# A change to a kernel

A Trainium2 kernel in raw Bass. Each change is traced through the code before it is run; then its result is given, and at the end why.

## The inputs

From the reference program:

~~~python
kernel_name = 'mk_rec_standalone_d1_rec_r8_043d27'
~~~

The reference program's inputs, by name, type and shape:

~~~text
r_numerical_input: float32 [2048, 13]
r_categorical_input: int32 [2048, 26]
L0_rec_emb_tables: float32 [26, 6250, 90]
L0_rec_cross_alphas: float32 [3, 2353]
L0_rec_cross_bias: float32 [3, 2353]
L0_rec_w1: float32 [1024, 2353]
L0_rec_b1: float32 [1024]
L0_rec_g1: float32 [1024]
L0_rec_be1: float32 [1024]
L0_rec_w2: float32 [512, 1024]
L0_rec_b2: float32 [512]
L0_rec_g2: float32 [512]
L0_rec_be2: float32 [512]
L0_rec_w3: float32 [256, 512]
L0_rec_b3: float32 [256]
L0_rec_bn_g: float32 [2609]
L0_rec_bn_b: float32 [2609]
L0_rec_wf: float32 [1, 2609]
L0_rec_bf: float32 [1]
~~~

## The kernel

This version passes the check below. Parts that the changes do not touch are left out, as marked.

~~~python
def wide_cross_mlp(nc, cat, num, table, vec, const, w1t, w2t, w3t, catl, w3n, out):
    from contextlib import ExitStack
    import concourse.bass as bass
    from concourse import mybir
    f32, f16, bf16, i32 = mybir.dt.float32, mybir.dt.float16, mybir.dt.bfloat16, mybir.dt.int32
    ALU = mybir.AluOpType
    ACT = mybir.ActivationFunctionType
    AX = mybir.AxisListType
    PT = 128
    NT, V, E = table.shape
    B, NUM = num.shape
    D = NT * E + NUM
    TILES = B // PT
    C = 2 * PT
    CHUNKS = B // C
    KT = -(-D // PT)
    DP = KT * PT
    LAST = D - (KT - 1) * PT
    TWIN = PT // 2
    assert LAST <= TWIN
    L1, L2, L3 = w1t.shape[2], w2t.shape[2], w3t.shape[2]
    M1, M2, M3 = L1 // PT, L2 // PT, L3 // PT
    NB = 512
    N2 = B // NB
    TB = NB // PT
    GK = NB // PT
    GROUPS = -(-KT // GK)
    YK = NB // C
    YBLOCKS = -(-KT // YK)
    NA = NT - 3
    assert NA * E >= (GROUPS - 1) * GK * PT
    SLOTS = 6
    ROW_TILES = range(3, TILES, 4)
    LOADS = 16
    assert min(ROW_TILES) >= 2
    SHIFT = 4
    BN = 6
    EPS = 1e-05
    ROOM = 14
    TINY = 2.0 ** -100
    BIAS = 127 << 22
    OVER = (191 + ROOM) << 23
    EXPONENT = 0x7F800000
    SEEN1 = TILES // 2
    SEEN2 = N2 // 2
    HELD = 4
    READS = TILES - HELD
    BACK = HELD - 2
    assert M1 * PT == 2 * NB and TB * M1 * PT <= 2 * DP
    num_rows = num.rearrange("(p t) c -> p t c", p=PT)
    table_rows = table.rearrange("a b c -> (a b) c")
    x_spill = nc.dram_tensor("x_spill", (READS * PT, D), f32).ap()
    xt_spill = nc.dram_tensor("xt_spill", (BACK, PT, 2 * KT * PT), f16).ap()
    ay_spill = nc.dram_tensor("ay_spill", (KT, PT), f32).ap()
    h_spill = nc.dram_tensor("h_spill", (TILES, PT, 2 * M1 * PT), f16).ap()
    ctx = ExitStack()
    with ctx:
        def sb(name, shape, dt=f32):
            return ctx.enter_context(nc.sbuf_tensor(name, shape, dt))
        def pb(name, shape):
            return ctx.enter_context(nc.psum_tensor(name, shape, f32))
        def sem(name):
            return ctx.enter_context(nc.semaphore(name))
        W1_WORDS = KT * L1
        HW = M1 * PT
        STAGE = 4 * HW
        arena = sb("arena", [PT, W1_WORDS + STAGE])
        assert SHIFT * L1 <= STAGE
        def words(lo, n):
            return arena[:, lo:lo + n]
        w1 = words(0, W1_WORDS).bitcast(f16).rearrange("p (k s m) -> p k s m", k=KT, s=2)
        w1_raw = words(SHIFT * L1, W1_WORDS).rearrange("p (k m) -> p k m", k=KT)
# ... lines 73 to 76 left out
        xT = [xT_sb[:, j * DP:(j + 1) * DP].bitcast(f16).rearrange("p (s k r) -> p s k r", s=2, k=KT) for j in range(2)]
        nat = sb("nat", [PT, SLOTS, DP])
        squares_sb = sb("squares_sb", [PT, (D + 1) // 2])
        squares = squares_sb[:, :].bitcast(bf16)[:, 0:D]
        spread = sb("spread", [PT, 2, 2, C])
        w2_raw = sb("w2_raw", [PT, M1, L2])
        w2 = nat[:, 4:6, :].rearrange("p s f -> p (s f)")[:, 0:M1 * L2].bitcast(f16).rearrange(
            "p (k s m) -> p k s m", k=M1, s=2)
        assert M1 * L2 <= 2 * DP
        raw_f, wrap_f = (nat[:, SLOTS - 1, j * TILES * NT:(j + 1) * TILES * NT].rearrange(
            "p (t f) -> p t f", t=TILES) for j in range(2))
        raw = raw_f.bitcast(i32)
        ixf = nat[:, SLOTS - 1, 2 * TILES * NT:3 * TILES * NT].rearrange("p (t f) -> p t f", t=TILES)
        HBLOCK = TB * HW
        h1_place = [nat[:, 0:2, :].rearrange("p s f -> p (s f)")[:, 0:HBLOCK],
                    *(words(j * HBLOCK, HBLOCK) for j in range(N2 - 1))]
        h1b = [place.bitcast(f16).rearrange("p (t s k r) -> p t s k r", t=TB, s=2, k=M1) for place in h1_place]
        AT = (N2 - 1) * HBLOCK
        H2W = M2 * NB
        h2f = [words(AT + q * H2W, H2W).rearrange("p (m r) -> p m r", m=M2) for q in range(2)]
        AT += 2 * H2W
        w3_raw = words(AT + H2W, M2 * L3).rearrange("p (k m) -> p k m", k=M2)
        assert AT + H2W + M2 * L3 <= W1_WORDS and 2 * H2W <= STAGE and N2 == 4
        h2_place = [words(AT, H2W), words(W1_WORDS, H2W), words(W1_WORDS + H2W, H2W), words(HBLOCK, H2W)]
        h2p = [place.bitcast(f16).rearrange("p (s m r) -> p s m r", s=2, m=M2) for place in h2_place]
        w3 = squares_sb[:, 0:M2 * L3].bitcast(f16).rearrange("p (k s m) -> p k s m", k=M2, s=2)
        WN = M3 * L2
        w3o = words(2 * HBLOCK, WN)
        w3o_rest = words(2 * HBLOCK + WN, WN)
        w3o_p = [words(2 * HBLOCK + 2 * WN + i * WN // 2, WN // 2).bitcast(bf16).rearrange("p (m k) -> p m k", m=M3)
                 for i in range(3)]
        assert 4 * WN <= HBLOCK
        a_row = nat[:, 0, :]
        read_slots = [w2_raw[:, :, :].rearrange("p k m -> p (k m)")[:, 0:D], nat[:, 1, 0:D], words(0, D)]
        held = [*(nat[:, 2 + i, :].bitcast(f16).rearrange("p (s k r) -> p s k r", s=2, k=KT) for i in range(BACK)), *xT]
        late = sb("late", [PT, (M2 + M3) * N2 * BN])
        h2_stats = late[:, 0:M2 * N2 * BN].rearrange("p (m i) -> p m i", m=M2)
        h3_stats = late[:, M2 * N2 * BN:].rearrange("p (m i) -> p m i", m=M3)
        row_index = late[0:TILES, 0:PT].bitcast(i32)
        row_raw, row_f, row_wrap = (nat[0:TILES, SLOTS - 1, 3 * TILES * NT + j * PT:3 * TILES * NT + (j + 1) * PT]
                                    for j in range(3))
        row_raw = row_raw.bitcast(i32)
        vec_sb = sb("vec_sb", [PT, vec.shape[1]])
        const_sb = sb("const_sb", [PT, const.shape[1]])
        ident = const_sb[:, 0:PT]
        table_base = const_sb[:, PT:PT + NT]
        ones = sb("ones", [PT, PT])
        index = sb("index", [PT, TILES, NT], i32)
        part1 = sb("part1", [PT, 4])
        cc = sb("cc", [PT, 3])
# ... lines 127 to 189 left out
        def take(n):
            at[0] += n
            return vec_sb[:, at[0] - n:at[0]]
        alpha = take(3 * KT).rearrange("p (k i) -> p k i", i=3)
        b0, b1x, b2x = take(KT), take(KT), take(KT)
# ... lines 195 to 214 left out
        s_dve = sem("s_dve")
        s_index, s_rowix = sem("s_index"), sem("s_rowix")
        s_rows = [sem(f"s_rows{s}") for s in range(SLOTS)]
        s_pad = sem("s_pad")
        s_gath, s_rest_in = [sem(f"s_gath{s}") for s in range(SLOTS)], [sem(f"s_rest_in{s}") for s in range(SLOTS)]
# ... lines 220 to 228 left out
        s_rownum, s_bcast, s_spread = sem("s_rownum"), sem("s_bcast"), sem("s_spread")
        s_times, s_yfill, s_yfree = sem("s_times"), sem("s_yfill"), sem("s_yfree")
        s_ystep, s_park = sem("s_ystep"), sem("s_park")
        s_xtout, s_xtin = [sem(f"s_xtout{j}") for j in range(2)], [sem(f"s_xtin{i}") for i in range(BACK)]
# ... lines 233 to 262 left out
        STEPS = KT * M1
        SUM_H_AT, DOTS_AT, SPREAD_AT, SUM_W2_AT, SUM_2_AT = 27, 33, 110, 60, 40
        Y_EVEN, Y_ODD, Y_OWN = {50: 2, 62: 3, 84: 4, 98: 5, 112: 6, 126: 7}, {40: 8, 86: 9}, {138: 0, 145: 1}
        Y_LAST = {118: 0, 140: 1}
        Y_SECOND = {(0, 1): 7, (0, 5): 8, (1, 1): 9}
        SHIFT2_AT = 110
        TURN_AT, TURN_OWN = {118: 0, 120: 1}, {1: 2, 5: 3, 13: 4}
        SUM_X_AT = 136
        EARLY = M1 - 3
        FIN_AT = 12
        LAYER = [(m, k) for g in ([0, 1], [2], [3], [4]) for m in range(2) for h in g
                 for k in range(GK * h, min(KT, GK * (h + 1)))]
        LAYER += [(m, k) for m in range(2, M1) for k in range(KT)]
        assert len(LAYER) == STEPS and GROUPS == 5
        def width(g):
            return min(GK, KT - GK * g)
        def place(t):
            return (t // 2) % 2, t % 2
        def turned(t):
            return YBLOCKS * (t // 2 + 1)
        start_banks = [*tp, *yb, side]
        def tp_bank(t, g):
            return start_banks[g] if t == 0 else tp[(t + g) % 2]
        def acc_bank(t, m):
            if t == 0:
                return acc[m // TB][:, (m % TB) * PT:(m % TB + 1) * PT]
            return acc[m % 2][:, 0:PT]
        def landed(t):
            return 16 * NA * (t // SLOTS + 1)
        def rest_landed(t):
            return sum(16 * (NT - NA - (u in ROW_TILES)) for u in range(t % SLOTS, t + 1, SLOTS))
        def rows_landed(t):
            return sum(16 * PT for u in range(t % SLOTS, t + 1, SLOTS) if u in ROW_TILES)
        @block.sync
        def _(sp):
            sp.dma_start(raw[:, 0:1, :], cat[:, 0:1, :]).then_inc(s_raw[0], 16)
            sp.dma_start(const_sb[:, :], const).then_inc(s_const, 16)
            sp.dma_start(raw[:, 1:TILES, :], cat[:, 1:TILES, :]).then_inc(s_raw[1], 16)
            sp.dma_start(row_raw, catl).then_inc(s_raw[1], 16)
            sp.dma_start(vec_sb[:, :], vec).then_inc(s_vec, 16)
            for j in range(-(-KT // SHIFT)):
                k = slice(j * SHIFT, min(KT, (j + 1) * SHIFT))
                sp.dma_start(w1_raw[:, k, :], w1t[:, k, :]).then_inc(s_w1[j], 16)
            sp.dma_start(w2_raw[:, :, :], w2t).then_inc(s_w2, 16)
            def numerical(t):
                s = t % SLOTS
                sp.dma_start(nat[:, s, NT * E:D], num_rows[:, t, :]).then_inc(s_num[s], 16)
            def single_rows(t, place):
                u = next((u for u in ROW_TILES if 0 < u - t <= 3), None)
                if u is None or LOADS * (3 * (t + 3 - u) + place) >= PT:
                    return
                i = LOADS * (3 * (t + 3 - u) + place)
                if i == 0:
                    if u < SLOTS:
                        sp.wait_ge(s_rowix, 1)
                    else:
                        sp.wait_ge(s_yfill, turned(u - SLOTS))
                _, at_rows = nc.values_load_multi_w_load_instructions(
                    row_index[u:u + 1, i:i + LOADS], engines=[mybir.EngineType.SP], min_val=(NT - 1) * V,
                    max_val=NT * V - 1, skip_runtime_bounds_check_because="VectorE has clamped them")
                for r, row in enumerate(at_rows):
                    sp.dma_start(nat[i + r:i + r + 1, u % SLOTS, (NT - 1) * E:NT * E],
                                 table_rows[bass.ds(row, 1), :]).then_inc(s_rows[u % SLOTS], 16)
            def spill(t):
                s = t % SLOTS
                sp.wait_ge(s_gath[s], landed(t))
                sp.wait_ge(s_rest_in[s], rest_landed(t))
                if t in ROW_TILES:
                    sp.wait_ge(s_rows[s], rows_landed(t))
                sp.wait_ge(s_num[s], 16 * (t // SLOTS + 1))
                sp.dma_start(x_spill[t * PT:(t + 1) * PT, :], nat[:, s, 0:D]).then_inc(s_spill[s], 16)
            def turned_out(t):
                sp.wait_ge(s_lo, GROUPS * (t + 1))
                sp.dma_start(xt_spill[t - READS, :, :], xT_sb[:, (t % 2) * DP:(t % 2 + 1) * DP].bitcast(f16)).then_inc(s_xtout[t % 2], 16)
            def turned_in(i):
                sp.dma_start(nat[:, 2 + i, :].bitcast(f16), xt_spill[i, :, :]).then_inc(s_xtin[i], 16)
            def h_out(t):
                sp.wait_ge(s_hlo, 2 * (t + 1))
                sp.dma_start(h_spill[t, :, :], hp[t % 2].rearrange("p s m r -> p (s m r)")).then_inc(s_hout[t % 2], 16)
            def h_in(j):
                for q in range(2):
                    sp.wait_ge(s_hout[q], 16 * (TB // 2) * (j + 1))
                sp.dma_start(h1b[j].rearrange("p t s k r -> p t (s k r)"),
                             h_spill[TB * j:TB * (j + 1), :, :].rearrange("t p n -> p t n")).then_inc(s_h1in[j], 16)
            def x_in(i):
                sp.dma_start(read_slots[i % 3], x_spill[i * PT:(i + 1) * PT, :]).then_inc(s_xin[i % 3], 16)
            sp.wait_ge(s_pad, 1)
            for t in range(SLOTS):
                numerical(t)
            for t in range(TILES):
# ... lines 353 to 356 left out
                if SLOTS <= u < TILES:
                    sp.wait_ge(s_yfill, turned(u - SLOTS))
                    numerical(u)
                single_rows(t, 1)
# ... lines 361 to 364 left out
                single_rows(t, 2)
            sp.wait_ge(s_yfill, turned(TILES - 3))
            h_in(0)
            sp.wait_ge(s_acc, M1 * TILES)
# ... lines 369 to 376 left out
            x_in(1)
            sp.wait_ge(s_yfill, turned(TILES - 1))
            for i in range(2):
                sp.wait_ge(s_xtout[i % 2], 16 * (BACK // 2))
# ... lines 381 to 398 left out
        def _(pool):
            nc.gpsimd.memset(nat[:, :, NT * E:DP], 0.0).then_inc(s_pad, 1)
            pool.wait_ge(s_index, 1)
            for t in range(TILES):
# ... lines 403 to 405 left out
                if t >= SLOTS:
                    pool.wait_ge(s_yfill, turned(t - SLOTS))
                for f in range(NT - 1 if t in ROW_TILES else NT):
                    nc.gpsimd.indirect_dma_start(
                        nat[:, s, f * E:(f + 1) * E], None, table_rows,
                        bass.IndirectOffsetOnAxis(ap=index[:, t, f:f + 1], axis=0),
                    ).then_inc(s_gath[s] if f < NA else s_rest_in[s], 16)
            for j in range(N2):
                for m in range(M2):
# ... lines 415 to 423 left out
        def _(act):
            def sum_squares(t, part):
                s = t % SLOTS
                f = slice(0, NA * E) if part == 0 else slice(NA * E, D)
                if part == 0:
                    act.wait_ge(s_gath[s], landed(t))
                else:
                    act.wait_ge(s_rest_in[s], rest_landed(t))
                    if t in ROW_TILES:
                        act.wait_ge(s_rows[s], rows_landed(t))
                    act.wait_ge(s_num[s], 16 * (t // SLOTS + 1))
                    twin = (KT - 1) * PT + TWIN
                    nc.scalar.copy(nat[:, s, twin:twin + LAST], nat[:, s, D - LAST:D])
                nc.scalar.activation(squares[:, f], nat[:, s, f], ACT.Square,
                                     accum_out=mx_x[:, t % 2, part:part + 1]).then_inc(s_askx, 1)
            def upper(t, g):
                p, j = place(t)
                if g == 0:
                    act.wait_ge(s_scale, t + 1)
                    if t >= 2:
                        act.wait_ge(s_acc, M1 * (t - 1))
                        if t - 2 >= READS:
                            act.wait_ge(s_xtout[t % 2], 16 * ((t - READS) // 2))
                act.wait_ge(s_tp, GROUPS * t + g + 1)
                n = width(g)
                nc.scalar.activation(xT[j][:, 0, GK * g:GK * g + n, :],
                                     tp_bank(t, g)[:, 0:n * PT].rearrange("p (k r) -> p k r", k=n),
                                     ACT.Copy, scale=sc_x[:, p, j:j + 1]).then_inc(s_hi, 1)
            def relu_h1(t, some):
                p, j = place(t)
                for m in some:
                    act.wait_ge(s_acc, M1 * t + m + 1 if t else TB * (m // TB + 1))
                    if m == 0:
                        act.wait_ge(s_ivx, t + 1)
                    if m == 0 and t >= 2:
                        act.wait_ge(s_hlo, 2 * (t - 1))
                    nc.scalar.activation(hf[t % 2][:, m, :], acc_bank(t, m), ACT.Relu,
                                         bias=b1[:, m:m + 1], scale=iv_h[:, p, j:j + 1]).then_inc(s_h1, 1)
            def sum_squares_h(t):
                act.wait_ge(s_h1, M1 * (t + 1))
                nc.scalar.activation(squares[:, 0:HW], hf[t % 2].rearrange("p m r -> p (m r)"), ACT.Square,
                                     accum_out=mx_h[:, t % 2:t % 2 + 1]).then_inc(s_askh, 1)
            def upper_h(t):
                act.wait_ge(s_hscale, t + 1)
                if t >= 2:
                    act.wait_ge(s_hout[t % 2], 16 * (t // 2))
                nc.scalar.activation(hp[t % 2][:, 0, :, :], hf[t % 2], ACT.Copy,
                                     scale=sc_h[:, t:t + 1]).then_inc(s_hhi, 1)
            def park_h(t):
                act.wait_ge(s_lo, GROUPS * (t + 2))
                act.wait_ge(s_hhi, t + 1)
                for q in range(2):
                    nc.scalar.copy(tp[q][:, :].rearrange("p (m r) -> p m r", m=TB),
                                   hp[t % 2][:, 0, TB * q:TB * (q + 1), :]).then_inc(s_park, 1)
            def times_p(t):
                s = t % SLOTS
                act.wait_ge(s_rownum, t // 2 + 1)
                act.wait_ge(s_tp, GROUPS * (t + 1))
                if t < READS:
                    act.wait_ge(s_spill[s], 16 * (t // SLOTS + 1))
                nc.scalar.activation(nat[:, s, 0:D], nat[:, s, 0:D], ACT.Copy,
                                     scale=pqt[:, 0, t % 2:t % 2 + 1]).then_inc(s_times, 1)
            def spread_rows(c):
                act.wait_ge(s_bcast, c + 1)
                nc.scalar.copy(spread[:, c % 2, :, :], yb[0][:, :].rearrange("p (i r) -> p i r", i=2)).then_inc(s_spread, 1)
            def root(n, var, scale=1.0):
                act.wait_ge(s_var, n)
                nc.scalar.activation(bn_tmp[:, 1, 0:var.shape[1]], var, ACT.Sqrt, bias=eps[:, 0:1],
                                     scale=scale).then_inc(s_root, 1)
            def upper_w1(k):
                if k >= SHIFT:
                    act.wait_ge(s_w1l, k - SHIFT + 1)
                nc.scalar.activation(w1[:, k, 0, :], w1_raw[:, k, :], ACT.Copy,
                                     scale=sc_w1[:, 0:1]).then_inc(s_w1h, 1)
            act.wait_ge(s_ones, 1)
            nc.scalar.activation(warm[:, :], ones[:, 0:1], ACT.Sqrt)
            act.wait_ge(s_vec, 16)
            act.wait_ge(s_w1s, 1)
            for k in range(2):
                upper_w1(k)
            for part in range(2):
                sum_squares(0, part)
            for k in range(2, 5):
                upper_w1(k)
            for g in range(GROUPS):
                upper(0, g)
            for k in range(5, KT):
                upper_w1(k)
            for part in range(2):
                sum_squares(1, part)
            relu_h1(0, range(TB))
            for g in range(2):
                upper(1, g)
            relu_h1(0, range(TB, M1))
            for t in range(1, TILES):
                for g in range(2, GROUPS):
                    upper(t, g)
                sum_squares_h(t - 1)
                relu_h1(t, range(2))
                upper_h(t - 1)
                if t < TILES - 1:
                    park_h(t - 1)
                relu_h1(t, [2])
                if t % 2:
                    times_p(t - 1)
                relu_h1(t, [3])
                if t % 2:
                    times_p(t)
                relu_h1(t, [4])
                if t < TILES - 1:
                    sum_squares(t + 1, 0)
                    relu_h1(t, [5])
                if t % 2:
                    spread_rows(t // 2)
                if t == SEEN1 + 1:
                    root(1, mv1[:, :, 1])
                if t < TILES - 1:
                    sum_squares(t + 1, 1)
                    relu_h1(t, [6])
                    for g in range(2):
                        upper(t + 1, g)
                    relu_h1(t, [7])
            def upper_w2(k):
                act.wait_ge(s_fold1, 1 if k < EARLY else 2)
                if k == 0:
                    act.wait_ge(s_yfill, turned(TILES - 5))
                nc.scalar.activation(w2[:, k, 0, :], w2_raw[:, k, :], ACT.Copy, scale=s2[:, k:k + 1]).then_inc(s_w2h, 1)
            t = TILES - 1
            relu_h1(t, [5])
            root(2, mv1[:, 0:EARLY, 1])
            relu_h1(t, [6])
            for k in range(3):
                upper_w2(k)
            relu_h1(t, [7])
            for k in range(3, EARLY):
                upper_w2(k)
            root(3, mv1[:, EARLY:M1, 1])
            for k in range(EARLY, M1):
                upper_w2(k)
            sum_squares_h(t)
            upper_h(t)
            def relu_h2(j, m):
                act.wait_ge(s_acc2, M2 * j + m + 1)
                if j >= 2:
                    act.wait_ge(s_h2l, M2 * (j - 2) + m + 1)
                    act.wait_ge(s_h2st, M2 * (j - 2) + m + 1)
                for q in range(TB):
                    r = slice(q * PT, (q + 1) * PT)
                    last = nc.scalar.activation(h2f[j % 2][:, m, r], ring2[(M2 * j + m) % len(ring2)][:, r], ACT.Relu,
                                                bias=bias2[:, m:m + 1], scale=iv2[:, TB * j + q:TB * j + q + 1])
                last.then_inc(s_h2, 1)
            def upper_h2(j, m):
                if m == 0 and j == 1:
                    act.wait_ge(s_hlo, 2 * TILES)
                    for q in range(2):
                        act.wait_ge(s_hout[q], 16 * (TILES // 2))
                if m == 0 and j == N2 - 1:
                    act.wait_ge(s_acc2, M2 * 3)
                act.wait_ge(s_h2, M2 * j + m + 1)
                nc.scalar.copy(h2p[j][:, 0, m, :], h2f[j % 2][:, m, :]).then_inc(s_h2h, 1)
            def upper_w3(k):
                act.wait_ge(s_fold2, max(k, 1))
                nc.scalar.activation(w3[:, k, 0, :], w3_raw[:, k, :], ACT.Copy, scale=s3[:, k:k + 1]).then_inc(s_w3h, 1)
            act.wait_ge(s_bias2, 1)
            for j in range(N2 - 1):
                for m in range(M2):
                    relu_h2(j, m)
                    upper_h2(j, m)
                    if j == 1 and m == 0:
                        root(4, mvy[:, :, 1])
                    if j == 1 and m == 1:
                        act.wait_ge(s_ayt, 1)
                        nc.scalar.copy(ayT, side[0:KT, AYT:AYT + PT]).then_inc(s_ayrow, 1)
                    if j == 2 and m == 0:
                        root(5, mv2[:, :, 1], sq_h2[:, 0:1])
            j = N2 - 1
# ... lines 600 to 623 left out
        def _(dve):
            v = nc.vector
            done = [0]
            def link(ins):
                done[0] += 1
                ins.then_inc(s_dve, 1)
                dve.wait_ge(s_dve, done[0])
            def largest(out, in_, axis=AX.X):
                return v.tensor_reduce(out, in_, axis, ALU.max, apply_absolute_value=True)
            def scale_of(col):
                link(v.tensor_scalar(bound[:, :], col, TINY, None, ALU.max))
                link(v.tensor_scalar(power[:, :], bound[:, :].bitcast(i32), EXPONENT, None, ALU.bitwise_and))
                link(v.reciprocal(rpower[:, :], power[:, :].bitcast(f32)))
            def scale_of_squares(col, sc):
                link(v.tensor_scalar(half[:, :], col.bitcast(i32), EXPONENT, 1, ALU.bitwise_and, ALU.logical_shift_right))
                v.tensor_scalar(over[:, :], half[:, :], -1.0, float(OVER), ALU.mult, ALU.add)
                link(v.tensor_scalar(power[:, :], half[:, :], float(BIAS), None, ALU.add))
                v.tensor_scalar(sc.bitcast(i32), over[:, :], EXPONENT, None, ALU.bitwise_and)
                link(v.tensor_scalar(power[:, :], power[:, :], EXPONENT, None, ALU.bitwise_and))
            def weight_scale(col, sc, iv):
                scale_of(col)
                link(v.tensor_scalar(sc[:, :], rpower[:, :], 2.0 ** ROOM, None, ALU.mult))
                link(v.tensor_scalar(iv[:, :], power[:, :].bitcast(f32), 2.0 ** -ROOM, None, ALU.mult))
            for i, t in enumerate((slice(0, 1), slice(1, TILES))):
                n = t.stop - t.start
                dve.wait_ge(s_raw[i], 16 * (i + 1))
# ... lines 650 to 653 left out
                if i == 1:
# ... lines 655 to 657 left out
                    link(v.tensor_scalar(row_f, row_f, 0.0, float(V - 1), ALU.max, ALU.min))
                    v.tensor_scalar(row_index[:, :], row_f, float((NT - 1) * V), None, ALU.add).then_inc(s_rowix, 1)
                dve.wait_ge(s_const, 16)
                v.tensor_tensor(index[:, t, :], ixf[:, t, :],
                                table_base.unsqueeze(1).broadcast_to([PT, n, NT]), ALU.add).then_inc(s_index, 1)
            dve.wait_ge(s_vec, 16)
            v.memset(eps[:, :], EPS)
# ... lines 665 to 685 left out
            def tile_scale(t):
                p, j = place(t)
                dve.wait_ge(s_sumx, t + 1)
                scale_of_squares(tiny[:, SUM_X:SUM_X + 1], sc_x[:, p, j:j + 1])
                dve.sem_inc(s_scale, 1)
                v.tensor_scalar(iv_x[:, t:t + 1], power[:, :].bitcast(f32), 2.0 ** -ROOM, None, ALU.mult)
                v.tensor_scalar(iv_h[:, p, j:j + 1], power[:, :].bitcast(f32), 2.0 ** -ROOM, iv_w1[:, 0:1],
                                ALU.mult, ALU.mult)
                link(v.tensor_scalar(iv_d[:, p, j:j + 1], power[:, :].bitcast(f32), 2.0 ** -ROOM, iv_al[:, 0:1],
                                     ALU.mult, ALU.mult))
                dve.sem_inc(s_ivx, 1)
            def lower(t, g):
                p, j = place(t)
                dve.wait_ge(s_hi, GROUPS * t + g + 1)
                n = width(g)
                part = [xT[j][:, q, GK * g:GK * g + n, :] for q in range(2)]
                v.scalar_tensor_tensor(out=part[1], in0=tp_bank(t, g)[:, 0:n * PT].rearrange("p (k r) -> p k r", k=n),
                                       scalar=sc_x[:, p, j:j + 1], in1=part[0],
                                       op0=ALU.mult, op1=ALU.subtract).then_inc(s_lo, 1)
            def lower_w1(k):
                dve.wait_ge(s_w1h, k + 1)
                q, part = (slice(TWIN, PT), 0) if k == KT - 1 else (slice(0, PT), 1)
                v.scalar_tensor_tensor(out=w1[q, k, part, :], in0=w1_raw[q, k, :], scalar=sc_w1[q, 0:1],
                                       in1=w1[q, k, 0, :], op0=ALU.mult, op1=ALU.subtract).then_inc(s_w1l, 1)
            def hidden_scale(t):
                dve.wait_ge(s_sumh, t + 1)
                scale_of_squares(tiny[:, SUM_H:SUM_H + 1], sc_h[:, t:t + 1])
                link(v.tensor_scalar(iv_hp[:, t:t + 1], power[:, :].bitcast(f32), 2.0 ** -ROOM, None, ALU.mult))
                dve.sem_inc(s_hscale, 1)
            def lower_h(t):
                if t < TILES - 2:
                    for q in range(2):
                        m = slice(TB * q, TB * (q + 1))
                        dve.wait_ge(s_park, 2 * t + q + 1)
                        v.scalar_tensor_tensor(out=hp[t % 2][:, 1, m, :], in0=hf[t % 2][:, m, :], scalar=sc_h[:, t:t + 1],
                                               in1=tp[q][:, :].rearrange("p (m r) -> p m r", m=TB),
                                               op0=ALU.mult, op1=ALU.subtract).then_inc(s_hlo, 1)
                else:
                    dve.wait_ge(s_hhi, t + 1)
                    v.scalar_tensor_tensor(out=hp[t % 2][:, 1, :, :], in0=hf[t % 2], scalar=sc_h[:, t:t + 1],
                                           in1=hp[t % 2][:, 0, :, :], op0=ALU.mult, op1=ALU.subtract).then_inc(s_hlo, 2)
            def h1_statistics(t, some):
                for m in some:
                    dve.wait_ge(s_h1, M1 * t + m + 1)
                    last = v.bn_stats(h1_stats[:, m, t * BN:(t + 1) * BN], hf[t % 2][:, m, :])
                return last
            def row_numbers(c):
                p = c % 2
# ... lines 734 to 751 left out
            def y_block(c, g):
                n, y = min(YK, KT - YK * g), yb[g % 2]
                before = 2 * KT * c + 2 * YK * g
                if g == 0:
                    dve.wait_ge(s_spread, c + 1)
                dve.wait_ge(s_yfill, YBLOCKS * c + g + 1)
                for row, b in enumerate((b0, b1x)):
                    for k in range(n):
                        yk = y[:, k * C:(k + 1) * C]
                        if row:
                            dve.wait_ge(s_ystep, before + k + 1)
                        v.scalar_tensor_tensor(out=yk, in0=spread[:, c % 2, row, :], scalar=b[:, YK * g + k:YK * g + k + 1],
                                               in1=yk, op0=ALU.mult, op1=ALU.add).then_inc(s_ystep, 1)
                for k in range(n):
# ... lines 766 to 768 left out
            def over_root(n, last, var, g, iv=None):
                last.then_inc(s_var, 1)
                dve.wait_ge(s_var, n)
                t = [bn_tmp[:, j, 0:var.shape[1]] for j in range(5)]
                if iv is None:
                    v.tensor_scalar(t[0], var, EPS, None, ALU.add)
                else:
                    v.tensor_scalar(t[0], var, iv, EPS, ALU.mult, ALU.add)
                dve.wait_ge(s_root, n)
# ... lines 778 to 781 left out
                def write(out):
                    return v.scalar_tensor_tensor(out=out, in0=t[3], scalar=1.5, in1=t[4], op0=ALU.add, op1=ALU.mult)
                return write
            def aggregate(mv, stats, k):
                for j in range(k):
                    last = v.bn_aggr(mv[:, j, :], stats[:, j, :])
                return last
            for k in range(3):
                lower_w1(k)
# ... lines 791 to 797 left out
            def second_weights():
                dve.wait_ge(s_w2, 16)
                link(largest(gw1[:, :], w2_raw[:, :, :]))
                link(v.tensor_tensor(gw1[:, :], gw1[:, :], g1, ALU.mult))
                v.tensor_tensor(gy, gy, wy, ALU.mult)
                v.tensor_tensor(g3, g3, w_h, ALU.mult)
                v.tensor_tensor(fin_h[:, 1, :], e3, w_h, ALU.mult)
                v.tensor_reduce(part2[:, 0:1], gw1[:, :], AX.X, ALU.add, apply_absolute_value=True)
            def second_shift():
                link(v.tensor_scalar(shift_tmp, w2_raw[:, 0, :], e1[:, 0:1], None, ALU.mult))
                for k in range(1, M1):
                    link(v.scalar_tensor_tensor(out=shift_tmp, in0=w2_raw[:, k, :], scalar=e1[:, k:k + 1], in1=shift_tmp,
                                                op0=ALU.mult, op1=ALU.add))
                dve.sem_inc(s_w2e, 1)
            def second_bounds():
                dve.wait_ge(s_shift2, 1)
                link(v.tensor_tensor(shift2[:, :], side[:, SH2:SH2 + M2], b2, ALU.add))
                link(largest(part2[:, 1:2], shift2[:, :]))
                link(v.scalar_tensor_tensor(out=part2[:, 0:1], in0=part2[:, 0:1], scalar=float(B) ** 0.5,
                                            in1=part2[:, 1:2], op0=ALU.mult, op1=ALU.add))
                dve.sem_inc(s_shift2r, 1)
                dve.sem_inc(s_2ask, 1)
            def second_scale():
                dve.wait_ge(s_2sum, 1)
                weight_scale(tiny[:, SUM_2:SUM_2 + 1], sc_h2, iv_h2)
                link(v.tensor_tensor(sq_h2[:, :], iv_h2[:, :], iv_h2[:, :], ALU.mult))
                dve.sem_inc(s_h2s, 1)
# ... lines 825 to 828 left out
            def ask_w2():
                last = aggregate(mv1, h1_stats[:, :, 0:SEEN1 * BN], M1)
                link(over_root(1, last, mv1[:, :, 1], gw1[:, :])(mu1[:, :]))
                link(largest(mx_2[:, :], mu1[:, :]))
                v.tensor_scalar(mx_2[:, :], mx_2[:, :], (TILES / SEEN1) ** 0.5, None, ALU.mult).then_inc(s_w2ask, 1)
            def scale_w2():
                dve.wait_ge(s_w2sum, 1)
                weight_scale(tiny[:, SUM_W:SUM_W + 1], sc_w2, iv_w2)
                link(v.tensor_scalar(g1, g1, sc_w2[:, 0:1], None, ALU.mult))
                dve.sem_inc(s_w2s, 1)
            for t in range(1, TILES - 1):
                for g in range(2, GROUPS - 1):
                    lower(t, g)
                h1_statistics(t - 1, range(5 if t > 1 else 0, M1))
                lower(t, GROUPS - 1)
                hidden_scale(t - 1)
                c = t // 2 - 1
                if t % 2:
# ... lines 847 to 857 left out
                    if t == SEEN1 + 1:
                        ask_w2()
                else:
                    y_block(c, 0)
                    y_block(c, 1)
# ... lines 863 to 873 left out
            def fold1(n, some):
                q = slice(some[0], some[-1] + 1)
                last = aggregate(mv1[:, q, :], h1_stats[:, q, :], len(some))
                over_root(n, last, mv1[:, q, 1], g1[:, q])(s2[:, q]).then_inc(s_fold1, 1)
                dve.wait_ge(s_fold1, n - 1)
            def lower_w2(some):
                for k in some:
                    dve.wait_ge(s_w2h, k + 1)
                    v.scalar_tensor_tensor(out=w2[:, k, 1, :], in0=w2_raw[:, k, :], scalar=s2[:, k:k + 1],
                                           in1=w2[:, k, 0, :], op0=ALU.mult, op1=ALU.subtract).then_inc(s_w2l, 1)
            def means1():
                link(v.tensor_scalar(mu1[:, :], mv1[:, :, 0], sc_mu[:, 0:1], None, ALU.mult))
                link(v.tensor_copy(mu1p[:, :, 0], mu1[:, :]))
                link(v.tensor_tensor(mu1p[:, :, 1], mu1[:, :], mu1p[:, :, 0], ALU.subtract))
            def scales2():
                link(v.reduce_max(iv_mu[:, :], iv_hp[:, :], axis=AX.X))
                link(v.reciprocal(sc_mu[:, :], iv_mu[:, :]))
                link(v.tensor_scalar(iv_corr[:, :], iv_mu[:, :], iv_w2[:, 0:1], -1.0, ALU.mult, ALU.mult))
                link(v.tensor_scalar(iv2[:, :], iv_hp[:, :], iv_w2[:, 0:1], sc_h2[:, 0:1], ALU.mult, ALU.mult))
            def bias_2():
                dve.wait_ge(s_corr2, 1)
                link(v.tensor_copy(corr2[:, :, :], side[:, 0:2 * M2].rearrange("p (m i) -> p m i", i=2)))
                link(v.tensor_tensor(corr2[:, :, 0], corr2[:, :, 0], corr2[:, :, 1], ALU.add))
                link(v.scalar_tensor_tensor(out=bias2[:, :], in0=corr2[:, :, 0], scalar=iv_corr[:, 0:1],
                                            in1=shift2[:, :], op0=ALU.mult, op1=ALU.add))
                link(v.tensor_scalar(bias2[:, :], bias2[:, :], sc_h2[:, 0:1], None, ALU.mult))
                dve.sem_inc(s_bias2, 1)
            def fold_block(g):
                dve.wait_ge(s_yfree, YBLOCKS * (CHUNKS - 1) + g + 1)
                return aggregate(mvy[:, YK * g:, :], y_stats[:, YK * g:, :], min(YK, KT - YK * g))
            def fold_y(last):
                over_root(4, last, mvy[:, :, 1], gy)(ay[:, :]).then_inc(s_ay, 1)
                dve.wait_ge(s_ay, 1)
                largest(mx_y[:, :], ay[:, :]).then_inc(s_yask, 1)
            def cross_constants():
                link(v.tensor_tensor(fin_tmp[:, 0, :], b0, ay[:, :], ALU.mult))
                link(v.tensor_tensor(fin_tmp[:, 1, :], b1x, ay[:, :], ALU.mult))
                link(v.tensor_tensor(fin_tmp[:, 3, :], mvy[:, :, 0], b2x, ALU.add))
                link(v.tensor_tensor(fin_tmp[:, 3, :], b2x, fin_tmp[:, 3, :], ALU.subtract))
                link(v.tensor_tensor(fin_tmp[:, 3, :], fin_tmp[:, 3, :], ay[:, :], ALU.mult))
                link(v.tensor_tensor(fin_tmp[:, 2, :], by, wy, ALU.mult))
                link(v.tensor_tensor(fin_tmp[:, 2, :], fin_tmp[:, 2, :], fin_tmp[:, 3, :], ALU.add))
                v.reduce_sum(fin_sum[:, 0:3], fin_tmp[:, 0:3, :], axis=AX.X).then_inc(s_fin1, 1)
# ... lines 917 to 929 left out
            def third_shift():
                dve.wait_ge(s_w3, 16)
                link(largest(gw2[:, :], w3_raw[:, :, :]))
                v.tensor_tensor(gw2[:, :], gw2[:, :], g2, ALU.mult)
                link(v.tensor_scalar(shift3_tmp, w3_raw[:, 0, :], e2[:, 0:1], None, ALU.mult))
                for k in range(1, M2):
                    link(v.scalar_tensor_tensor(out=shift3_tmp, in0=w3_raw[:, k, :], scalar=e2[:, k:k + 1], in1=shift3_tmp,
                                                op0=ALU.mult, op1=ALU.add))
                dve.sem_inc(s_w3e, 1)
            reads = iter(range(READS))
            def read_out(n):
                for _ in range(n):
                    i = next(reads)
                    x = read_slots[i % 3]
                    dve.wait_ge(s_xin[i % 3], 16 * (i // 3 + 1))
                    v.tensor_tensor_reduce(out=x, in0=x, in1=a_row[:, 0:D],
                                           scale=1.0, scalar=0.0, op0=ALU.mult, op1=ALU.add,
                                           accum_out=xa[:, i:i + 1]).then_inc(s_xa, 1)
            def h2_statistics(j, some):
                for m in some:
                    dve.wait_ge(s_h2, M2 * j + m + 1)
                    last = v.bn_stats(h2_stats[:, m, j * BN:(j + 1) * BN], h2f[j % 2][:, m, :])
                    last.then_inc(s_h2st, 1)
            def ask_w3():
                dve.wait_ge(s_h2st, M2 * SEEN2)
                last = aggregate(mv2, h2_stats[:, :, 0:SEEN2 * BN], M2)
                link(over_root(5, last, mv2[:, :, 1], gw2[:, :], sq_h2[:, 0:1])(gw2[:, :]))
                link(largest(mx_3[:, :], gw2[:, :]))
                v.tensor_scalar(mx_3[:, :], mx_3[:, :], (N2 / SEEN2) ** 0.5, None, ALU.mult).then_inc(s_3ask, 1)
            def scale_w3():
                dve.wait_ge(s_3sum, 1)
                weight_scale(tiny[:, SUM_3:SUM_3 + 1], sc_w3, iv_w3)
                link(v.tensor_tensor(iv_w3[:, :], iv_w3[:, :], iv_h2[:, :], ALU.mult))
                dve.sem_inc(s_w3s, 1)
                v.tensor_tensor(sq_w3[:, :], iv_w3[:, :], iv_w3[:, :], ALU.mult)
                link(v.tensor_scalar(g2, g2, sc_w3[:, 0:1], None, ALU.mult))
            def fold2(n, some):
                q = slice(some[0], some[-1] + 1)
                dve.wait_ge(s_h2st, M2 * (N2 - 1) + some[-1] + 1)
                last = aggregate(mv2[:, q, :], h2_stats[:, q, :], len(some))
                over_root(n, last, mv2[:, q, 1], g2[:, q], sq_h2[:, 0:1])(s3[:, q]).then_inc(s_fold2, 1)
                dve.wait_ge(s_fold2, n - 5)
                link(v.tensor_copy(mu2p[:, q, 0], mv2[:, q, 0]))
                v.tensor_tensor(mu2p[:, q, 1], mv2[:, q, 0], mu2p[:, q, 0], ALU.subtract)
            def lower_w3(some):
                for k in some:
                    dve.wait_ge(s_w3h, k + 1)
                    v.scalar_tensor_tensor(out=w3[:, k, 1, :], in0=w3_raw[:, k, :], scalar=s3[:, k:k + 1],
                                           in1=w3[:, k, 0, :], op0=ALU.mult, op1=ALU.subtract).then_inc(s_w3l, 1)
            def h3_statistics(q):
                j, m = divmod(q, M3)
                dve.wait_ge(s_acc3, q + 1)
                ins = v.bn_stats(h3_stats[:, m, j * BN:(j + 1) * BN], ring3[q % len(ring3)][:, :])
                ins.then_inc(s_h3, 1)
# ... lines 984 to 1088 left out
        def _(pe):
            mm = nc.tensor.matmul
            def total(asked, n, col, numbers, given):
                pe.wait_ge(asked, n)
                w = numbers.shape[1]
                mm(tiny[:, col:col + w], ones[:, :], numbers, start=True, stop=True).then_inc(given, 1)
            def split_mm(out, w, x, first, last):
                mm(out, w(0), x(0), start=first, stop=False)
                mm(out, w(0), x(1), start=False, stop=False)
                return mm(out, w(1), x(0), start=False, stop=last)
            def mean_product(w, mu, kt, mt):
                for m in range(mt):
                    for k in range(kt):
                        q = slice(m * PT, (m + 1) * PT)
                        mm(side[:, 2 * m:2 * m + 2], w[:, k, 0, q], mu[:, k, :], start=(k == 0), stop=False)
                        last = mm(side[:, 2 * m:2 * m + 1], w[:, k, 1, q], mu[:, k, 0:1], start=False, stop=(k == kt - 1))
                return last
            def turn(t, g):
                s = t % SLOTS
                if g == 0:
                    pe.wait_ge(s_gath[s], landed(t))
                if t:
                    pe.wait_ge(s_lo, GROUPS * t + g - 1)
                if t >= 2 and g == 0:
                    pe.wait_ge(s_hlo, 2 * (t - 1))
                for k in range(width(g)):
                    last = nc.tensor.transpose(tp_bank(t, g)[:, k * PT:(k + 1) * PT],
                                               nat[:, s, (GK * g + k) * PT:(GK * g + k + 1) * PT], ident)
                last.then_inc(s_tp, 1)
            def turned_times(out, x, numbers, n, some):
                for k in some:
                    mm(out[:, 0:2 * n], x[:, 0, k, :], numbers(k, 2 * n), start=(k == 0), stop=False)
                    last = mm(out[:, 0:n], x[:, 1, k, :], numbers(k, n), start=False, stop=(k == KT - 1))
                return last
            def dots(t, g):
                if g == 0 and t % 2 == 0 and t:
                    pe.wait_ge(s_rownum, t // 2)
                if g == 0 and t == 2:
                    pe.wait_ge(s_shift2r, 1)
                o = 8 * (t % 2)
                last = turned_times(side[:, o:o + 8], xT[t % 2], lambda k, n: al[:, k, :, :].rearrange("p s i -> p (s i)")[:, 0:n], 3,
                                    range(GK * g, GK * g + width(g)))
                if t % 2 and g == GROUPS - 1:
                    last.then_inc(s_dots, 1)
            def spread_rows(c):
                pe.wait_ge(s_rownum, c + 1)
                if c:
                    pe.wait_ge(s_yfree, YBLOCKS * c - 1)
                for row in range(2):
                    for j in range(2):
                        o = row * C + j * PT
                        last = nc.tensor.transpose(yb[0][:, o:o + PT],
                                                   pqt[:, 1 + row, j:j + 1].broadcast_to([PT, PT]), ident)
                last.then_inc(s_bcast, 1)
            def turn_y(c, g):
                if g == 0:
                    pe.wait_ge(s_times, 2 * (c + 1))
                    pe.wait_ge(s_spread, c + 1)
                if c or g >= 2:
                    pe.wait_ge(s_yfree, YBLOCKS * c + g - 1)
                for k in range(min(YK, KT - YK * g)):
                    for j in range(2):
                        o, f = k * C + j * PT, (YK * g + k) * PT
                        last = nc.tensor.transpose(yb[g % 2][:, o:o + PT], nat[:, (2 * c + j) % SLOTS, f:f + PT], ident)
                last.then_inc(s_yfill, 1)
            def first(t, m, k, opens):
                x = xT[t % 2]
                out = acc_bank(t, m)
                q = slice(m * PT, (m + 1) * PT)
                if k < KT - 1:
                    split_mm(out, lambda s: w1[:, k, s, q], lambda s: x[:, s, k, :], opens, False)
                else:
                    mm(out, w1[:, k, 0, q], x[:, 0, k, :], start=False, stop=False)
                    mm(out, w1[:, k, 0, q], x[:, 1, k, :], start=False, stop=t > 0 or m % TB == TB - 1).then_inc(s_acc, 1)
            def sum_x(t):
                for part in range(2):
                    pe.wait_ge(s_askx, 2 * t + part + 1)
                    last = mm(tiny[:, SUM_X:SUM_X + 1], ones[:, :], mx_x[:, t % 2, part:part + 1],
                              start=part == 0, stop=part == 1)
                last.then_inc(s_sumx, 1)
# ... lines 1169 to 1226 left out
            for t in range(1, TILES):
                for n, (m, k) in enumerate(LAYER):
                    if k == 0:
                        pe.wait_ge(s_h1, M1 * t + m - 1 if t > 1 else TB if m == 0 else M1 + m - 1)
                    if m == 0 and k % GK == 0:
                        pe.wait_ge(s_lo, GROUPS * t + k // GK + 1)
                    between(t, n)
                    first(t, m, k, k == 0)
            def second(j, k, m):
                last = split_mm(ring2[(M2 * j + m) % len(ring2)][:, :].rearrange("p (t r) -> p t r", t=TB),
                                lambda s: w2[:, k, s, m * PT:(m + 1) * PT],
                                lambda s: h1b[j][:, :, s, k, :], k == 0, k == M1 - 1)
                if k == M1 - 1:
                    last.then_inc(s_acc2, 1)
# ... lines 1241 to 1331 left out
def kernel(r_numerical_input, r_categorical_input, L0_rec_emb_tables, L0_rec_cross_alphas, L0_rec_cross_bias,
# ... lines 1333 to 1338 left out
    P = 128
    def columns(v):
        v = np.asarray(v).reshape(-1)
        n = -(-v.shape[0] // P)
        full = np.zeros((n * P,), v.dtype)
        full[:v.shape[0]] = v
        return full.reshape(n, P).T
    def weights(w, twins=False):
        w = np.asarray(w)
        kt = -(-w.shape[1] // P)
        full = np.zeros((kt * P, w.shape[0]), w.dtype)
        full[:w.shape[1]] = w.T
        if twins:
            last = (kt - 1) * P
            full[last + P // 2:last + P // 2 + w.shape[1] - last] = w.T[last:]
        return np.ascontiguousarray(full.reshape(kt, P, w.shape[0]).transpose(1, 0, 2))
# ... lines 1355 to 1377 left out
    args = [nc.dram_tensor(name, a.shape, mybir.dt.from_np(a.dtype), kind="ExternalInput").ap()
            for name, a in arrays.items()]
    out = nc.dram_tensor("out", (cat.shape[0], 1), mybir.dt.float32, kind="ExternalOutput").ap()
# ... lines 1381 to 1383 left out
~~~

## The check

Each version is built for the chip and then run in the instruction-level simulator with its race detector on. The run must end, and the outputs must be finite and agree with the reference within bounds. A version can fail by a data race, a semaphore race, a deadlock, NaN or inf, wrong values, a read of memory that it has not written, or a refusal by the build. The simulator fills memory that was never written with NaN and refuses most reads of bytes that still belong to an earlier tile.

## Change 1, to the kernel above

~~~diff
--- before.py
+++ after.py
@@ -30,8 +30,11 @@
     NA = NT - 3
     assert NA * E >= (GROUPS - 1) * GK * PT
     SLOTS = 6
-    ROW_TILES = range(3, TILES, 4)
+    SP_TILES, BOTH_TILES = range(3, TILES, 4), range(5, TILES, 4)
+    ROW_TILES = (*SP_TILES, *BOTH_TILES)
     LOADS = 16
+    SP_ROWS, ACT_ROWS = 3 * LOADS, 4
+    assert SP_ROWS + 20 * ACT_ROWS == PT
     assert min(ROW_TILES) >= 2
     SHIFT = 4
     BN = 6
@@ -308,10 +311,13 @@
                 s = t % SLOTS
                 sp.dma_start(nat[:, s, NT * E:D], num_rows[:, t, :]).then_inc(s_num[s], 16)
             def single_rows(t, place):
-                u = next((u for u in ROW_TILES if 0 < u - t <= 3), None)
-                if u is None or LOADS * (3 * (t + 3 - u) + place) >= PT:
+                u = next((u for u in SP_TILES if 0 < u - t <= 3), None)
+                if u is not None and LOADS * (3 * (t + 3 - u) + place) < PT:
+                    i = LOADS * (3 * (t + 3 - u) + place)
+                elif t + 2 in BOTH_TILES and LOADS * place < SP_ROWS:
+                    u, i = t + 2, LOADS * place
+                else:
                     return
-                i = LOADS * (3 * (t + 3 - u) + place)
                 if i == 0:
                     if u < SLOTS:
                         sp.wait_ge(s_rowix, 1)
@@ -459,6 +465,24 @@
                         act.wait_ge(s_hlo, 2 * (t - 1))
                     nc.scalar.activation(hf[t % 2][:, m, :], acc_bank(t, m), ACT.Relu,
                                          bias=b1[:, m:m + 1], scale=iv_h[:, p, j:j + 1]).then_inc(s_h1, 1)
+            def few_rows(t, m):
+                u = next((u for u in BOTH_TILES if 0 < u - t <= 3), None)
+                if u is None:
+                    return
+                i = SP_ROWS + ACT_ROWS * (M1 * (t + 3 - u) + m)
+                if i >= PT:
+                    return
+                if i == SP_ROWS:
+                    if u < SLOTS:
+                        act.wait_ge(s_rowix, 1)
+                    else:
+                        act.wait_ge(s_yfill, turned(u - SLOTS))
+                _, at_rows = nc.values_load_multi_w_load_instructions(
+                    row_index[u:u + 1, i:i + ACT_ROWS], engines=[mybir.EngineType.Activation], min_val=(NT - 1) * V,
+                    max_val=NT * V - 1, skip_runtime_bounds_check_because="VectorE has clamped them")
+                for r, row in enumerate(at_rows):
+                    act.dma_start(nat[i + r:i + r + 1, u % SLOTS, (NT - 1) * E:NT * E],
+                                  table_rows[bass.ds(row, 1), :]).then_inc(s_rows[u % SLOTS], 16)
             def sum_squares_h(t):
                 act.wait_ge(s_h1, M1 * (t + 1))
                 nc.scalar.activation(squares[:, 0:HW], hf[t % 2].rearrange("p m r -> p (m r)"), ACT.Square,
@@ -519,20 +543,26 @@
                 for g in range(2, GROUPS):
                     upper(t, g)
                 sum_squares_h(t - 1)
-                relu_h1(t, range(2))
+                for m in range(2):
+                    relu_h1(t, [m])
+                    few_rows(t, m)
                 upper_h(t - 1)
                 if t < TILES - 1:
                     park_h(t - 1)
                 relu_h1(t, [2])
+                few_rows(t, 2)
                 if t % 2:
                     times_p(t - 1)
                 relu_h1(t, [3])
+                few_rows(t, 3)
                 if t % 2:
                     times_p(t)
                 relu_h1(t, [4])
+                few_rows(t, 4)
                 if t < TILES - 1:
                     sum_squares(t + 1, 0)
                     relu_h1(t, [5])
+                    few_rows(t, 5)
                 if t % 2:
                     spread_rows(t // 2)
                 if t == SEEN1 + 1:
@@ -540,9 +570,11 @@
                 if t < TILES - 1:
                     sum_squares(t + 1, 1)
                     relu_h1(t, [6])
+                    few_rows(t, 6)
                     for g in range(2):
                         upper(t + 1, g)
                     relu_h1(t, [7])
+                    few_rows(t, 7)
             def upper_w2(k):
                 act.wait_ge(s_fold1, 1 if k < EARLY else 2)
                 if k == 0:
~~~

### Trace

1. The hunks in order.
   - Constants: `ROW_TILES` becomes the tuple `(*SP_TILES, *BOTH_TILES)`, and `SP_ROWS` and `ACT_ROWS` are new.
   - `single_rows`: SP also loads rows 0 to 47 of a tile in `BOTH_TILES`, into `nat`, on `s_rows`.
   - `few_rows`: ACT loads four indices of `row_index` and starts four DMAs into `nat`, incrementing `s_rows[u % SLOTS]`.
   - Main loop of ACT: `few_rows(t, m)` follows each `relu_h1` of m, and `relu_h1(t, range(2))` becomes two calls.
   - Through `ROW_TILES`, Pool's field count, `rest_landed` and `rows_landed` change.

2. Sizes. `N2 == 4` with `NB = 512` gives B = 2048, TILES = 16 and READS = 12. `M1 * PT == 2 * NB` gives M1 = 8. The Y tables name blocks 0 to 9, so YBLOCKS = 10 and KT is 19 or 20. `Y_OWN` and the other tables reach step 145, and either KT allows that. SP_TILES = 3, 7, 11, 15 and BOTH_TILES = 5, 9, 13. The new assert is 48 + 20*4 = 128, which holds. `min(ROW_TILES)` is 3.

3. Does SP cover rows 0 to 47 exactly? At t=2, place 2, the SP index is 16*(3*2+2) = 128, so the first branch fails. Then t+2 = 4 is not in BOTH_TILES, and the call returns. At t=3 the next SP tile is 7, at distance 4, so u is None. Then t+2 = 5 gives i = 0, 16, 32. t=7 serves tile 9 and t=11 serves tile 13 in the same way. At t=15, 17 is outside. Tiles 3, 7, 11 and 15 keep their 128 rows. The place 0 call lies in omitted lines, but it served tile 3's index 0 before, so it exists.

4. Does ACT cover 48 to 127? For u=5, t=2 gives i = 48 + 4m, that is 48..76. t=3 gives 80..108. t=4 gives 112, 116, 120, 124 for m = 0..3, and m=4 gives 128 and returns. That is 20 calls of four rows. For u=9, t = 6, 7, 8. For u=13, t = 10, 11, 12, always below TILES-1, so the calls under `if t < TILES - 1` are all reached. No row is missed or doubled.

5. Counts on `s_rows`. Slot 3 holds tiles 3, 9, 15, with thresholds 2048, 4096, 6144. Slot 1 holds 7 and 13, with 2048 and 4096. Slot 5 holds 5 and 11. Each row tile makes 128 DMAs of 16. Pool issues NT-1 fields for these tiles, and `rest_landed` subtracts 16 for each, because `u in ROW_TILES` works on the tuple.

6. Two queues now increment one semaphore. Could a wait be met by the wrong set? The Trainium skill's DMA page warns that DMAs in flight sharing a semaphore can fill a partial count. Here the threshold is the whole sum of both queues, so every increment is needed. Could tile 9's increments arrive before a wait for tile 3's 2048? ACT first passes `act.wait_ge(s_yfill, turned(u - SLOTS))`, turned(3) = 20. That needs `times_p(3)`, which waits `s_spill` of tile 3, whose spill had passed its own wait on `s_rows`. ACT's own wait in `sum_squares(3, 1)` is earlier in its stream. SP waits on the same turned(3). Tile 13 after 7 goes the same way with turned(7) = 40, so the sets stay apart.

7. Is the slot free when ACT writes? Only the first call of a tile waits, at i == 48. The later calls are later on ACT's stream, and `s_yfill` only rises. turned(3) says the last transposes of chunk 1 read `nat` slot 3, and the spill and `times_p` came before those. Rows 0..47 from SP and 48..127 from ACT lie on different partitions. Pool's fields stop below (NT-1)*E, and the numbers start at NT*E.

8. Tile 5 uses slot 5, where the index scratch lies, which no row tile used so early before. Does column (NT-1)*E overlap it? The scratch ends at 3*16*NT + 3*128 = 48NT + 384. `numerical(5)` writes NT*E onward after only `s_pad`, so a race-free starting version needs 48NT + 384 <= NT*E. The assert gives (NT-3)*E >= 2048, so the row column starts at 2048 + 2E or above. With E = 64 that is at least 2176. For KT = 19 and `LAST <= 64`, D <= 2368 gives NT <= 37 with a scratch end at most 2160; with NT = 36 the figures are 2112 and 2240. Disjoint for E = 64, and for the printed tables, NT = 26 and E = 90, where the figures are 1632 and 2250.

9. Are the indices there when ACT reads them? `act.wait_ge(s_rowix, 1)` stands before the first load, at t=2, m=0, and `v.tensor_scalar(row_index...)` raises it. Tiles 9 and 13 come later on ACT. `row_index` has TILES rows, and `row_raw` is loaded whole from `catl`, so rows 5, 9 and 13 are written. `late` is reused by `h2_stats` only after `s_h2`, which ACT raises after this loop.

10. Can ACT block on itself? `sum_squares(5, 1)` runs in loop t=4 after `relu_h1(t, [5])`, and the last ACT rows of tile 5 were issued at m=3. The same holds at t=8 and t=12. The new `s_yfill` wait at t=6 follows `relu_h1(6, [0])`, which needs `s_acc` of 49. PE has then finished tile 5, whose `Y_ODD` steps filled blocks 8 and 9 of chunk 1, so 20 is reached.

11. Can SP block ACT? `spill(5)` needs ACT up to loop 4, m=3. ACT there needs `upper_h(3)`, that is `s_hout[1] >= 16` from `h_out(1)`, and earlier `s_spill` of tiles 2 and 3. A cycle would need `spill(5)` before `h_out(1)` on SP. The exact place of spill and h_out is in omitted lines. A lag of four tiles is not suggested by anything printed. `spill(13)` would lie at or beyond READS.

12. PE's reads of the row columns: group 2 onward waits `s_lo >= 5t+1`, which follows `upper(t, 0)`, `s_scale` and `sum_squares(t, 1)` with its wait on `s_rows`. Groups 0 and 1 read columns below 1024, covered by `s_gath`.

13. Legality. The DMA page lists ACT beside SP as an HWDGE issuer. The copy is plain, same dtype, [1, E], with no transpose or cast. The register load has the form used on SP, with four values instead of sixteen. `few_rows` uses `M1`, `turned` and `row_index`, all defined before.

14. Weighing. No printed line shows a fault. The riskiest new access is ACT's DMA into a reused slot, tile 9 over tile 3, closed by `act.wait_ge(s_yfill, turned(u - SLOTS))`. What remains is SP's omitted order against `spill(5)`, and register use on ACT. The forecast is a pass.

Verdict before the run: it passes the check (chance of passing: 77 in 100).

### Result

The version passed the check. It also gave the right result on a Trainium2 chip.

## Why change 1 passed

A near version deadlocked:

~~~text
DeadlockException: Deadlock detected!
simulate(): machine quiescent with 45 timeline(s) still parked — deadlock:
  core 0 I-14251: parked on SemWait { wait: SyncWait { sync_type: semaphore, id: 148, ant_name: Some("s_askx"), wait_mode: sem_ge_imm, wait_value: Some(12), wait_reg: None }, receive_overhead_ns: 29 }
  core 0 I-14267
~~~

From that version to this one:

~~~diff
--- before.py
+++ after.py
@@ -34,6 +34,6 @@
     ROW_TILES = (*SP_TILES, *BOTH_TILES)
     LOADS = 16
-    SP_ROWS, ACT_ROWS = 2 * LOADS, 4
-    assert SP_ROWS + 3 * 8 * ACT_ROWS == PT
+    SP_ROWS, ACT_ROWS = 3 * LOADS, 4
+    assert SP_ROWS + 20 * ACT_ROWS == PT
     assert min(ROW_TILES) >= 2
     SHIFT = 4
@@ -471,4 +471,6 @@
                     return
                 i = SP_ROWS + ACT_ROWS * (M1 * (t + 3 - u) + m)
+                if i >= PT:
+                    return
                 if i == SP_ROWS:
                     if u < SLOTS:
~~~

ACT both issues part of a shared tile's rows and later waits for all of them. In iteration t = 4, `sum_squares(t + 1, 1)` waits `s_rows[s]` for `rows_landed(5)` = 128 × 16 = 2048. It stands before `few_rows(t, 6)` and `few_rows(t, 7)`.

The near version had 32 SP rows and 24 ACT calls per tile. Its calls at t = 4, m = 6 and m = 7 would start rows 120 to 127. At the wait only 120 × 16 = 1920 could have arrived, so ACT waits for DMAs behind itself in its own stream.

The message agrees: `s_askx` with wait value 12 equals `2 * t + part + 1` for t = 5, part = 1, which is `sum_x(5)` waiting for that `sum_squares`. The printed part does not show ACT's own wait, so that link is likely rather than named.

Here 48 SP rows leave 80. The last call is t = 4, m = 3, with 48 + 4 × 19 = 124, and `if i >= PT: return` ends the rest. All ACT rows are therefore issued before the wait; tiles 9 and 13 repeat this at t = 8 and 12.

The rule comes from the code: an in-order stream cannot pass a wait for increments it issues afterwards. The near version on a chip: not run.

The trace in hindsight. The forecast was right. Step 10 decided it: the last ACT rows of tile 5 go out at m = 3, ahead of `sum_squares(5, 1)`. That is exactly the order the near version broke, although step 14 named slot reuse as the riskiest access instead. 

Step 10's block timing rests on the omitted `between`, step 11 on SP's omitted order of spill and h_out, and step 3 on an unprinted place 0 call. The passes settle that these cause no failure in this build, and that the ACT register loads build and give the right result on the chip.

To carry over. When an engine takes over part of a load that it also waits for, list its calls by iteration and check that the last one is issued before that engine's own wait for the full count.
